# A change to a kernel

A Trainium2 kernel in raw Bass. Each change is traced through the code before it is run; then its result is given, and at the end why.

## The inputs

From the reference program:

~~~python
kernel_name = 'mk_xattn_ffn_d1_seqx_r8_5e5ba4'
~~~

The reference program's inputs, by name, type and shape:

~~~text
x: float32 [4, 256, 256]
ctx_512: float32 [4, 256, 64]
L0_xattn_Wq: float32 [64, 64]
L0_xattn_Wk: float32 [64, 64]
L0_xattn_gamma_raw: float32 []
L0_ffn_gate_w: float32 [256, 8]
L0_ffn_fc1_w: float32 [8, 256, 256]
L0_ffn_fc1_b: float32 [8, 256]
L0_ffn_fc2_w: float32 [8, 256, 256]
L0_ffn_fc2_b: float32 [8, 256]
L0_ffn_alpha: float32 [8]
~~~

## The kernel

This version passes the check below. Parts that the changes do not touch are left out, as marked.

~~~python
from contextlib import ExitStack
from math import erf, exp, pi
from concourse import mybir
P = 128
ALU = mybir.AluOpType
ACT = mybir.ActivationFunctionType
AX = mybir.AxisListType
F32 = mybir.dt.float32
# ... lines 9 to 22 stand in the diff
def normal_density(z):
    return exp(-z * z / 2) / (2 * pi) ** 0.5
def normal_quantile(share):
    low, high = -8.0, 8.0
    for _ in range(60):
        middle = (low + high) / 2
        if (1 + erf(middle / 2 ** 0.5)) / 2 < share:
            low = middle
        else:
            high = middle
    return low
def small_columns(experts, chunks):
    return [("gamma", 1), ("alpha", experts), ("gate_w", chunks * experts), ("b1", experts * chunks),
            ("identity", P), ("expert", experts), ("above", 8 * ROUNDS), ("split", 2)]
def xattn_moe_program(nc, x, attn, small, w, b2, out):
    HID = x.shape[2]
    D = attn.shape[0]
    TOKENS = attn.shape[1] - 2 * D
    EXPERTS = w.shape[1]
    N = HID
    BATCHES = TOKENS // N
    TILES = N // P
    CH = HID // P
    STEPS = BATCHES * EXPERTS
    SIM_SCALE = 1.0 / ((D // HEADS) ** 0.5 * HEADS)
    TOP_K = max(1, int(N * TOP_K_RATIO))
    ALL_ROUNDS = (TOP_K + 7) // 8
    LAST = (TOP_K - 1) % 8
    WINDOW = 8 * ROUNDS
    MIDDLE = TOP_K - (WINDOW + 1) / 2
    Z = normal_quantile(1 - (MIDDLE + 0.5) / N)
    SIGMA = (pi / 2) ** 0.5 / N ** 2
    PER_COUNT = DAMPING * SIGMA / (N * normal_density(Z))
    with ExitStack() as ctx:
        def sb(name, shape, dt=F32):
            return ctx.enter_context(nc.sbuf_tensor(name, shape, dt))
        def bank(name):
            return ctx.enter_context(nc.psum_tensor(name, [P, 512], F32))
        def sem(name):
            return ctx.enter_context(nc.semaphore(name))
        attn_sb = sb("attn_sb", [D, 2 * D + TOKENS])
        wq_sb, wk_sb, ctx_sb = attn_sb[:, 0:D], attn_sb[:, D:2 * D], attn_sb[:, 2 * D:]
        x_sb = sb("x_sb", [P, BATCHES, TILES, HID])
# ... lines 66 to 71 left out
        gamma_sb, alpha_sb, ident_sb, iota_sb, above_sb, split_sb = (
            cut[n] for n in ("gamma", "alpha", "identity", "expert", "above", "split"))
        gate_sb = cut["gate_w"].rearrange("p (c e) -> p c e", c=CH)
        b1_sb = cut["b1"].rearrange("p (e c) -> p e c", c=CH)
        w_sb = sb("w_sb", [P, EXPERTS, 2, CH, HID])
# ... lines 77 to 80 left out
        gate_parts = sb("gate_parts", [P, CH, 2, EXPERTS], F32R)
        w_hi = sb("w_hi", [P, EXPERTS, 2, CH, HID], F32R)
        w_lo = sb("w_lo", [P, EXPERTS, 2, CH, HID], F32R)
        m_sb = sb("m_sb", [D, D])
        u_sb = sb("u_sb", [D, TOKENS])
        sim = sb("sim", [P, BATCHES, TILES, N])
        act_waste = sb("act_waste", [P, TILES, N])
        row_sum = sb("row_sum", [P, BATCHES, TILES])
        spread = sb("spread", [P, BATCHES, TILES])
        neg_mean = sb("neg_mean", [P, TILES])
        neg_guess = sb("neg_guess", [P, BATCHES, TILES])
        signs = sb("signs", [P, BATCHES, TILES])
        off = sb("off", [P, TILES])
        guess = sb("guess", [P, TILES])
        above = sb("above", [P, TILES, N])
        count = sb("count", [P, TILES])
        few = sb("few", [P, TILES])
        missed = sb("missed", [P, TILES])
        ones = sb("ones", [P, 1])
        any_missed = sb("any_missed", [1, BATCHES])
        left = sb("left", [P, TILES, N])
        top = sb("top", [P, TILES, WINDOW])
        top8 = sb("top8", [P, TILES, 8])
        chosen = sb("chosen", [P, TILES, WINDOW])
        threshold = sb("threshold", [P, TILES])
        half = sb("half", [P, BATCHES, TILES, N])
# ... lines 107 to 121 stand in the diff
        xt_lo = sb("xt_lo", [P, 2, CH, N], F32R)
        logits = sb("logits", [P, TILES, EXPERTS])
        logits_t = sb("logits_t", [2 * EXPERTS, N])
        best = sb("best", [P, TILES, 8])
        best_at = sb("best_at", [P, TILES, 8], U32)
        best_f = sb("best_f", [P, TILES, 2])
        gap = sb("gap", [P, TILES])
        gap_th = sb("gap_th", [P, TILES])
        score = sb("score", [P, TILES, 2])
# ... lines 131 to 133 left out
        comb_hi = sb("comb_hi", [PARTS * EXPERTS, N], F32R)
        comb_parts = sb("comb_parts", [PARTS * EXPERTS, N], F32R)
        h_act = sb("h_act", [P, 2, CH, N])
        h_hi = sb("h_hi", [P, LAG + 1, CH, N], F32R)
        h_lo = sb("h_lo", [P, LAG + 1, CH, N], F32R)
        acc = sb("acc", [P, 2, TILES, HID])
        p_h = [bank("p_h0"), bank("p_h1")]
        p_y = [bank("p_y0"), bank("p_y1")]
        p_s = bank("p_s")
        p_a = bank("p_a")
        p_x = bank("p_x")
        def y_bank(s, t):
            return p_s if s == STEPS - 1 and t == 1 else p_y[s % 2]
        XT_BANKS = (p_x, p_a)
        p_g = bank("p_g")
        def tiled(b):
            return b[:, :].rearrange("p (t n) -> p t n", t=TILES)
        attn_in = sem("attn_in")
        ctx_in = sem("ctx_in")
        x_in = [sem("x_in0"), sem("x_in_rest")]
        small_in = sem("small_in")
        b2_in = sem("b2_in")
        w_in = [sem(f"w_in{e}") for e in range(EXPERTS)]
        out_done = [sem(f"out_done{b}") for b in range(BATCHES)]
        m_ready = sem("m_ready")
# ... lines 159 to 165 stand in the diff
        gam_th = sem("gam_th")
        gam_ready = sem("gam_ready")
        sig_th = sem("sig_th")
        sig_ready = sem("sig_ready")
        spread_ready = sem("spread_ready")
        mean_ready = sem("mean_ready")
        guess_ready = sem("guess_ready")
        signs_ready = sem("signs_ready")
        off_ready = sem("off_ready")
        counted = sem("counted")
        missed_ready = sem("missed_ready")
        missed_sum = sem("missed_sum")
        missed_known = sem("missed_known")
        search = sem("search")
        search_all = [sem(f"search_all{b}") for b in range(BATCHES)]
        chosen_ready = sem("chosen_ready")
        masked = sem("masked")
        masked_t = sem("masked_t")
        ln1_stats = sem("ln1_stats")
        ln1_agg = sem("ln1_agg")
        better_ready = sem("better_ready")
# ... lines 187 to 192 stand in the diff
        base_sum = sem("base_sum")
# ... lines 194 to 200 stand in the diff
        xt_hi_ready = sem("xt_hi_ready")
        xt_lo_ready = sem("xt_lo_ready")
        gate_hi_ready = sem("gate_hi_ready")
        gate_lo_ready = sem("gate_lo_ready")
        logits_t_ready = sem("logits_t_ready")
        logits_t_copied = sem("logits_t_copied")
        logits_ready = sem("logits_ready")
        gating = sem("gating")
        gap_ready = sem("gap_ready")
# ... lines 210 to 217 left out
        const_set = sem("const_set")
        w_hi_early = sem("w_hi_early")
        w_hi_ready = sem("w_hi_ready")
        w_lo_ready = [[sem(f"w_lo_ready{e}_{j}") for j in range(2)] for e in range(EXPERTS)]
        h_ready = sem("h_ready")
        h_act_ready = sem("h_act_ready")
        h_hi_ready = sem("h_hi_ready")
        h_lo_ready = sem("h_lo_ready")
        h_lo_last = sem("h_lo_last")
        y_ready = sem("y_ready")
        y_added = sem("y_added")
        block = ctx.enter_context(nc.Block())
        COMB_T = p_g[0:PARTS * EXPERTS, 0:N]
# ... lines 231 to 237 stand in the diff
            if b == 0 and t:
                engine.wait_ge(sim0_copied, TILES - 1)
            else:
                engine.wait_ge(sim_copied, sim_count(b, t) if b else 1)
        @block.sync
# ... lines 243 to 252 stand in the diff
                    sp.dma_start(b2_sb[:], b2).then_inc(b2_in, 16)
                if e == 3:
                    sp.dma_start(x_sb[:, 1:].rearrange("p b t n -> p (b t) n"), x[:, TILES:]).then_inc(x_in[1], 16)
            for b in range(BATCHES - 1):
                sp.wait_ge(y_added, (b + 1) * EXPERTS)
                sp.dma_start(out[:, b * TILES:(b + 1) * TILES], acc[:, b % 2]).then_inc(out_done[b], 16)
            for t in range(TILES):
                b = BATCHES - 1
                sp.wait_ge(y_added, STEPS + t)
                sp.dma_start(out[:, b * TILES + t], acc[:, b % 2, t]).then_inc(out_done[b], 16)
            for b in range(BATCHES):
                sp.wait_ge(out_done[b], 16 if b < BATCHES - 1 else 16 * TILES)
        @block.tensor
        def _(pe):
            def u_of(b):
# ... lines 268 to 291 stand in the diff
                u_of(0)
                sim_of(0)
# ... lines 294 to 302 stand in the diff
                    pe.wait_ge(masked, b * TILES + r + 1)
                    for t in range(TILES):
                        last = nc.tensor.transpose(tiled(p_a)[:, t, r * P:(r + 1) * P],
                                                   half[:, b, r, t * P:(t + 1) * P], ident_sb)
                last.then_inc(masked_t, 1)
            def transpose_xn(b):
                pe.wait_ge(x1_ready, (b + 1) * TILES)
                if b:
                    pe.wait_ge(xt_lo_ready, b * CH)
                for t in range(TILES):
                    pe.wait_ge(xn_ready, b * TILES + t + 1)
# ... lines 314 to 318 left out
            def gate(b):
# ... lines 320 to 323 left out
                for n, (v, k) in enumerate((v, k) for v in (xt_hi, xt_lo) for k in range(CH)):
                    last = nc.tensor.matmul(LOGITS_T, gate_parts[:, k].rearrange("p j e -> p (j e)"),
# ... lines 326 to 338 left out
                                               comb[:, b, t].rearrange("p j e -> p (j e)"), ident_sb)
                last.then_inc(comb_tr, 1)
            def bias_sums(b):
                pe.wait_ge(comb_parts_ready, b + 1)
                if b == 0:
                    pe.wait_ge(b2_parts_ready, 1)
                else:
                    pe.wait_ge(b2_added, b)
                for t in range(TILES):
# ... lines 348 to 358 stand in the diff
                    pe.wait_ge(w_lo_ready[e][0], 1)
                if s >= 2:
                    pe.wait_ge(h_act_ready, s - 1)
                else:
                    pe.wait_ge(sim_copied, sim_count(BATCHES - 1, TILES - 1))
                trio = [(w_, xt_hi, k) for k in range(CH) for w_ in (w_hi, w_lo)]
                trio += [(w_hi, xt_lo, k) for k in range(CH)]
                for c in range(CH):
                    dst = tiled(p_h[s % 2])[:, c, :]
                    for n, (w_, v, k) in enumerate(trio):
                        if e == 0 and c == 0 and w_ is w_hi:
                            pe.wait_ge(xt_hi_ready if v is xt_hi else xt_lo_ready, b * CH + k + 1)
# ... lines 371 to 373 left out
            def down(s):
                b, e = divmod(s, EXPERTS)
                if b == 0:
                    pe.wait_ge(w_lo_ready[e][1], 1)
# ... lines 378 to 380 left out
                for t in range(TILES):
                    if s == STEPS - 1 and t == 1:
                        pe.wait_ge(b2_added, BATCHES)
                    dst = tiled(y_bank(s, t))[:, t, :]
                    trio = [(v, w_, k) for v, w_ in ((h_hi, w_hi), (h_hi, w_lo), (h_lo, w_hi)) for k in range(CH)]
                    for n, (v, w_, k) in enumerate(trio):
                        if t == 0 and v is h_lo and k == 0 and s < STEPS - 1:
                            pe.wait_ge(h_lo_ready, s + 1)
                        if t == 0 and v is h_lo and s == STEPS - 1:
                            pe.wait_ge(h_lo_last, k + 1)
                        last = nc.tensor.matmul(dst, v[:, s % (LAG + 1), k, t * P:(t + 1) * P], w_[:, e, 1, k, :],
                                                start=n == 0, stop=n == len(trio) - 1)
# ... lines 393 to 402 stand in the diff
                if more and e == 7:
                    transpose_xn(b + 1)
                if s < STEPS:
                    up(s)
                    if e == 0:
                        gate(b)
                    if e == 1:
                        turn_logits(b)
                    if e == 4:
# ... lines 412 to 414 left out
                if more and e == 2:
                    sum_missed(b + 1)
# ... lines 417 to 421 left out
        def _(act):
            def u_copy(b):
                act.wait_ge(u_ready, b + 1)
                nc.scalar.activation(u_sb[:, b * N:(b + 1) * N], U_BANKS[b][0:D, 0:N], ACT.Copy,
                                     scale=SIM_SCALE).then_inc(u_copied, 1)
            def sim_copy(b):
                for t in range(TILES if b else 1):
                    act.wait_ge(sim_ready, (b + 1) * TILES if b else 1)
                    nc.scalar.activation(sim[:, b, t], tiled(SIM_BANKS[b][t])[:, t, :], ACT.Copy,
                                         accum_out=row_sum[:, b, t:t + 1]).then_inc(sim_copied, 1)
            def spread_of(b):
                for t in range(TILES):
                    wait_for_sim(act, b, t)
                    nc.scalar.activation(act_waste[:, t], sim[:, b, t], ACT.Abs, scale=-float(N),
                                         bias=row_sum[:, b, t:t + 1],
                                         accum_out=spread[:, b, t:t + 1]).then_inc(spread_ready, 1)
            def signs_of(b):
                for t in range(TILES):
                    act.wait_ge(guess_ready, b * TILES + t + 1)
                    nc.scalar.activation(act_waste[:, t], sim[:, b, t], ACT.Sign, bias=neg_guess[:, b, t:t + 1],
                                         accum_out=signs[:, b, t:t + 1]).then_inc(signs_ready, 1)
            def sigmoid(b):
                nc.scalar.activation(half[:, b], sim[:, b], ACT.Tanh, scale=0.5).then_inc(sig_th, 1)
# ... lines 445 to 447 left out
                nc.scalar.activation(half[:, b], half[:, b], ACT.Identity, scale=gam[:, 1:2],
                                     bias=gam[:, 1:2]).then_inc(sig_ready, 1)
            def weight_hi(e):
                act.wait_ge(w_in[e], 16)
                nc.scalar.activation(w_hi[:, e], w_sb[:, e], ACT.Copy).then_inc(w_hi_ready, 1)
            def xt_hi_of(b):
                if b >= 2:
                    act.wait_ge(h_ready, (b - 1) * EXPERTS)
                for k in range(CH):
                    act.wait_ge(xn_t, b * CH + k + 1)
                    nc.scalar.activation(xt_hi[:, b % 2, k], XT_BANKS[k][:, 0:N], ACT.Copy).then_inc(xt_hi_ready, 1)
            def gelu(s):
# ... lines 460 to 463 left out
                for c in range(CH):
                    last = nc.scalar.activation(h_act[:, s % 2, c], tiled(p_h[s % 2])[:, c, :], ACT.Gelu,
                                                bias=b1_sb[:, e, c:c + 1])
                last.then_inc(h_act_ready, 1)
            def hidden_hi(s):
                act.wait_ge(h_act_ready, s + 1)
                if s > LAG:
                    act.wait_ge(y_ready, s - LAG)
                nc.scalar.activation(h_hi[:, s % (LAG + 1)], h_act[:, s % 2], ACT.Copy).then_inc(h_hi_ready, 1)
            def comb_hi_of(b):
                act.wait_ge(comb_tr, b + 1)
                nc.scalar.activation(comb_hi[:], COMB_T, ACT.Copy).then_inc(comb_hi_ready, 1)
            nc.scalar.preload_act_table(ACT.Gelu)
# ... lines 477 to 502 stand in the diff
                more = b + 1 < BATCHES
                if e == 7 and more:
                    xt_hi_of(b + 1)
                gelu(s)
                if e == 0:
# ... lines 508 to 513 stand in the diff
                if e == 2 and more:
                    sigmoid(b + 1)
                if e == 4:
                    comb_hi_of(b)
                if e == 5 and b + 2 < BATCHES:
                    spread_of(b + 2)
                if e == 7 and b + 2 < BATCHES:
                    signs_of(b + 2)
# ... lines 522 to 534 stand in the diff
            def base(b):
                pool.wait_ge(ln1_mul, b + 1)
                for t in range(TILES):
                    last = nc.gpsimd.tensor_scalar(x_sb[:, b, t], x_sb[:, b, t], mul1[:, b, t:t + 1],
                                                   add1[:, b, t:t + 1], ALU.mult, ALU.add)
                last.then_inc(base_ready, 1)
            def add_masked(b):
                pool.wait_ge(masked, (b + 1) * TILES)
                pool.wait_ge(base_ready, b + 1)
                nc.gpsimd.tensor_tensor(x_sb[:, b], x_sb[:, b], half[:, b], ALU.add).then_inc(base_sum, 1)
            def hidden_lo(s):
                pool.wait_ge(h_hi_ready, s + 1)
                if s > LAG:
                    pool.wait_ge(y_ready, s - LAG)
                nc.gpsimd.tensor_tensor(h_lo[:, s % (LAG + 1)], h_act[:, s % 2], h_hi[:, s % (LAG + 1)],
                                        ALU.subtract).then_inc(h_lo_ready, 1)
# ... lines 551 to 571 stand in the diff
                    base(b + 1)
                if more and e == 3:
                    add_masked(b + 1)
                if more and e == 5:
                    rstd(veps2, rstd2, b + 1, ln2_veps, ln2_rstd)
                if s == 5:
                    weight_lo(DVE_SPLITS[0], matrices=(1,))
                if s == 7:
# ... lines 580 to 595 stand in the diff
                    dve.wait_ge(y_ready, s - LAG)
# ... lines 597 to 604 stand in the diff
                nc.vector.scalar_tensor_tensor(add1[:, b, :], mv1[:, b, :, 0], gam[:, 3:4], rstd1[:, b, :], ALU.mult,
                                               ALU.mult).then_inc(ln1_mul, 1)
            def gamma_terms():
                dve.wait_ge(gam_th, 1)
                nc.vector.tensor_scalar(gam[:, 1:2], gam[:, 0:1], 0.125, 0.125, ALU.mult, ALU.add)
# ... lines 610 to 626 stand in the diff
                                        accum_out=row_sum[:, 0, t:t + 1]).then_inc(sim0_copied, 1)
            def mean(b, t):
                wait_for_sim(dve, b, t)
                nc.vector.tensor_scalar(neg_mean[:, t:t + 1], row_sum[:, b, t:t + 1], -1.0 / N, None,
                                        ALU.mult).then_inc(mean_ready, 1)
# ... lines 632 to 672 stand in the diff
                    tile_before()
                    step_of_tile(nc.vector.max(top[:, t, 8 * r:8 * r + 8], left[:, t]))
            def drop_eight(r):
                for t in range(TILES):
                    tile_before()
                    step_of_tile(nc.vector.match_replace(left[:, t], top[:, t, 8 * r:8 * r + 8], left[:, t], REPLACED))
            def choose(b):
                for t in range(TILES):
                    dve.wait_ge(search, steps[0] - TILES + 1 + t)
                    nc.vector.scalar_tensor_tensor(chosen[:, t], above_sb, count[:, t:t + 1], top[:, t, :],
                                                   ALU.is_equal, ALU.mult,
                                                   accum_out=threshold[:, t:t + 1]).then_inc(chosen_ready, 1)
            def know_missed(b):
                dve.wait_ge(missed_sum, b + 1)
                nc.vector.tensor_reduce(any_missed[:, b:b + 1], p_a[0:1, 0:TILES], AX.X, ALU.add).then_inc(
                    missed_known, 1)
            def search_everything(b):
                dve.wait_ge(search, steps[0])
                n = 0
                for r in range(ALL_ROUNDS):
                    last_round = r == ALL_ROUNDS - 1
                    for t in range(TILES):
                        if n >= TILES:
                            dve.wait_ge(search_all[b], n - TILES + 1)
                        nc.vector.max(top[:, t, 0:8] if last_round else top8[:, t],
                                      left[:, t] if r else sim[:, b, t]).then_inc(search_all[b], 1)
                        n += 1
                    for t in range(TILES):
                        if last_round:
                            nc.vector.memset(count[:, t:t + 1], TOP_K - 1 - LAST).then_inc(search_all[b], 1)
                        else:
                            dve.wait_ge(search_all[b], n - TILES + 1)
                            nc.vector.match_replace(left[:, t], top8[:, t], left[:, t] if r else sim[:, b, t],
                                                    REPLACED).then_inc(search_all[b], 1)
                        n += 1
                dve.wait_ge(search_all[b], n)
            def search_again_if_missed(b):
                dve.wait_ge(missed_known, b + 1)
                rows = nc.vector.value_load(any_missed[0:1, b:b + 1].bitcast(I32))
                with nc.vector.If(rows > 0):
                    search_everything(b)
            def mask(b):
# ... lines 715 to 721 stand in the diff
                for t in range(TILES):
                    dve.wait_ge(masked, b * TILES + t + 1)
                    last = nc.vector.tensor_tensor(x_sb[:, b, t], x_sb[:, b, t], half[:, b, t], ALU.add)
                last.then_inc(base_sum, 1)
            def residual(b):
                dve.wait_ge(masked_t, b + 1)
                dve.wait_ge(base_sum, b + 1)
# ... lines 729 to 735 stand in the diff
                    dve.wait_ge(xn_t, b * CH)
                for t in range(TILES):
                    nc.vector.tensor_scalar(xn[:, t], x1[:, b, t], mv2[:, b, t, 0:1], rstd2[:, b, t:t + 1],
                                            ALU.subtract, ALU.mult).then_inc(xn_ready, 1)
            def xt_lo_of(b):
                for k in range(CH):
                    dve.wait_ge(xt_hi_ready, b * CH + k + 1)
                    nc.vector.tensor_tensor(xt_lo[:, b % 2, k], XT_BANKS[k][:, 0:N], xt_hi[:, b % 2, k],
                                            ALU.subtract).then_inc(xt_lo_ready, 1)
# ... lines 745 to 750 left out
            def top2(b):
                dve.wait_ge(logits_ready, b + 1)
                step(nc.vector.tensor_reduce(logits[:], LOGIT_PARTS.rearrange("p t j e -> p t e j"), AX.X, ALU.add))
# ... lines 754 to 757 left out
                nc.vector.tensor_tensor(gap[:], best[:, :, 0], best[:, :, 1], ALU.subtract).then_inc(gap_ready, 1)
# ... lines 759 to 762 left out
            def combine(b):
# ... lines 764 to 769 left out
                step(nc.vector.tensor_scalar(score[:, :, 0], gap_th[:], 0.5, 0.5, ALU.mult, ALU.add))
                step(nc.vector.tensor_scalar(score[:, :, 1], gap_th[:], -0.5, 0.5, ALU.mult, ALU.add))
                settle()
                step(nc.vector.tensor_tensor(picked[:], picked[:], score[:].unsqueeze(3).to_broadcast(by_rank),
                                             ALU.mult))
                settle()
                step(nc.vector.tensor_tensor(weight[:], picked[:, :, 0], picked[:, :, 1], ALU.add))
                settle()
                nc.vector.tensor_tensor(comb[:, b], weight[:].unsqueeze(2).to_broadcast(by_part),
                                        alpha_sb.unsqueeze(1).unsqueeze(1).to_broadcast(by_part),
                                        ALU.mult).then_inc(comb_ready, 1)
                dve.wait_ge(comb_ready, b + 1)
            def comb_parts_of(b):
# ... lines 783 to 785 left out
                nc.vector.scalar_tensor_tensor(comb_parts[:], comb_hi[:], split_sb[0:PARTS * EXPERTS, 0:1], COMB_T,
                                               ALU.mult, ALU.add).then_inc(comb_parts_ready, 1)
            def b2_parts_of():
                dve.wait_ge(b2_hi_ready, 1)
                nc.vector.scalar_tensor_tensor(b2_parts[:], b2_hi[:], split_sb[0:PARTS * EXPERTS, 1:2], b2_sb[:],
                                               ALU.mult, ALU.add).then_inc(b2_parts_ready, 1)
            def add_biases(b):
                dve.wait_ge(b2_ready, b + 1)
                dve.wait_ge(y_added, b * EXPERTS + B2_AFTER + 1)
                nc.vector.tensor_tensor(acc[:, b % 2], acc[:, b % 2], tiled(p_s), ALU.add).then_inc(b2_added, 1)
            def add_expert(s):
# ... lines 797 to 804 left out
                for t in range(TILES):
                    if s == STEPS - 1:
                        dve.wait_ge(y_ready, s + 1 + t)
                    so_far = acc[:, b % 2, t] if e else x1[:, b, t]
                    last = nc.vector.scalar_tensor_tensor(acc[:, b % 2, t], tiled(y_bank(s, t))[:, t, :],
                                                          comb[:, b, t, 0, e:e + 1], so_far, ALU.mult, ALU.add)
                    if t == TILES - 1 or s == STEPS - 1:
                        last.then_inc(y_added, 1)
            def guesses(b):
                for t in range(TILES):
# ... lines 815 to 839 stand in the diff
            know_missed(0)
            drop_eight(1)
            search_again_if_missed(0)
            take_eight(2)
            choose(0)
            mask(0)
            add_masked(0)
            residual(0)
# ... lines 848 to 850 left out
            ln1(1)
            b2_parts_of()
            weight_lo(DVE_SPLITS[0])
            for s in range(STEPS + LAG):
# ... lines 855 to 871 left out
                if more and e == 2:
                    take_eight(1)
                    know_missed(nxt)
                    ln1_affine(nxt)
# ... lines 876 to 881 left out
                if s == 4:
                    weight_lo(DVE_SPLITS[1])
# ... lines 884 to 891 left out
                if e == EXPERTS - 1 and nxt + 1 < BATCHES:
                    guesses(nxt + 1)
                    ln1(nxt + 1)
# ... lines 895 to 900 left out
def kernel(x, ctx_512, L0_xattn_Wq, L0_xattn_Wk, L0_xattn_gamma_raw, L0_ffn_gate_w, L0_ffn_fc1_w, L0_ffn_fc1_b,
# ... lines 902 to 905 left out
    B, S, H = x.shape
# ... lines 907 to 909 left out
    def rows(w):
# ... lines 911 to 914 left out
    parts = {
# ... lines 916 to 922 left out
        "above": repeated(max(1, int(S * TOP_K_RATIO)) - 1 - np.arange(8 * ROUNDS)),
    }
    arrays = {
        "x": np.asarray(x).reshape(T, P, H).transpose(1, 0, 2),
        "attn": np.concatenate([np.asarray(L0_xattn_Wq), np.asarray(L0_xattn_Wk),
                                np.asarray(ctx_512).reshape(B * S, -1).T], axis=1),
        "small": np.concatenate([parts[name] for name, _ in small_columns(E, C)], axis=1),
        "w": np.stack([rows(L0_ffn_fc1_w), rows(L0_ffn_fc2_w)], axis=2),
# ... lines 931 to 940 left out
~~~

## The check

Each version is built for the chip and then run in the instruction-level simulator with its race detector on. The run must end, and the outputs must be finite and agree with the reference within bounds. A version can fail by a data race, a semaphore race, a deadlock, NaN or inf, wrong values, a read of memory that it has not written, or a refusal by the build. The simulator fills memory that was never written with NaN and refuses most reads of bytes that still belong to an earlier tile.

## Change 1, to the kernel above

~~~diff
--- before.py
+++ after.py
@@ -9,14 +9,17 @@
 F32R = mybir.dt.float32r
 U32 = mybir.dt.uint32
 I32 = mybir.dt.int32
+BF16 = mybir.dt.bfloat16
 TOP_K_RATIO = 0.3
 HEADS = 4
 LN_EPS = 1e-5
 REPLACED = -3.0e38
 ROUNDS = 3
 DAMPING = 0.8
-EARLY = 1
-BEFORE_LN2 = 4
+POOL_HI = 2
+WARM_FIRST = 9
+WARM_BEFORE_MASK = 14
+WARM_BEFORE_XN = 18
 DVE_SPLITS = (6, 7)
 B2_AFTER = 4
 LAG = 2
@@ -107,15 +110,16 @@
         gam = sb("gam", [P, 4])
         stats = sb("stats", [P, TILES, 6])
         mv1 = sb("mv1", [P, BATCHES, TILES, 2])
-        veps1 = sb("veps1", [P, BATCHES, TILES])
         rstd1 = sb("rstd1", [P, BATCHES, TILES])
         mul1 = sb("mul1", [P, BATCHES, TILES])
         add1 = sb("add1", [P, BATCHES, TILES])
         stats2 = sb("stats2", [P, TILES, 6])
         mv2 = sb("mv2", [P, BATCHES, TILES, 2])
+        rstd2 = sb("rstd2", [P, BATCHES, TILES])
+        veps1 = sb("veps1", [P, BATCHES, TILES])
         veps2 = sb("veps2", [P, BATCHES, TILES])
-        rstd2 = sb("rstd2", [P, BATCHES, TILES])
         neg_half = sb("neg_half", [P, TILES])
+        warm = sb("warm", [P, N], BF16)
         x1 = sb("x1", [P, BATCHES, TILES, HID])
         xn = sb("xn", [P, TILES, HID])
         xt_hi = sb("xt_hi", [P, 2, CH, N], F32R)
@@ -159,7 +163,7 @@
         m_copied = sem("m_copied")
         u_ready = sem("u_ready")
         u_copied = sem("u_copied")
-        u_mid_copied = sem("u_mid_copied")
+        warm_set = sem("warm_set")
         sim_ready = sem("sim_ready")
         sim_copied = sem("sim_copied")
         sim0_copied = sem("sim0_copied")
@@ -187,6 +191,7 @@
         few_ready = sem("few_ready")
         b2_added = sem("b2_added")
         ln1_veps = sem("ln1_veps")
+        ln2_veps = sem("ln2_veps")
         ln1_rstd = sem("ln1_rstd")
         ln1_mul = sem("ln1_mul")
         base_ready = sem("base_ready")
@@ -194,7 +199,6 @@
         x1_ready = sem("x1_ready")
         ln2_stats = sem("ln2_stats")
         ln2_agg = sem("ln2_agg")
-        ln2_veps = sem("ln2_veps")
         ln2_rstd = sem("ln2_rstd")
         xn_ready = sem("xn_ready")
         xn_t = sem("xn_t")
@@ -231,7 +235,7 @@
         LOGITS_T = p_g[0:2 * EXPERTS, 0:N]
         LOGIT_PARTS = p_g[:, N:N + TILES * 2 * EXPERTS].rearrange("p (t j e) -> p t j e", t=TILES, j=2)
         U_BANKS = (p_a, p_x, p_y[0], p_y[1])
-        SIM_BANKS = ((p_s, p_h[0]), (p_h[1],) * TILES, (p_g,) * TILES, (p_s,) * TILES)
+        SIM_BANKS = ((p_s, p_h[0]), (p_h[1],) * TILES, (p_g,) * TILES, (p_y[0],) * TILES)
         def sim_count(b, t):
             return 1 + (b - 1) * TILES + t + 1
         def wait_for_sim(engine, b, t):
@@ -243,10 +247,10 @@
         def _(sp):
             first = 2 * D + N
             sp.dma_start(attn_sb[:, 0:first], attn[:, 0:first]).then_inc(attn_in, 16)
+            sp.dma_start(x_sb[:, 0], x[:, 0:TILES]).then_inc(x_in[0], 16)
+            sp.dma_start(attn_sb[:, first:], attn[:, first:]).then_inc(ctx_in, 16)
             sp.dma_start(small_sb[:], small).then_inc(small_in, 16)
-            sp.dma_start(x_sb[:, 0], x[:, 0:TILES]).then_inc(x_in[0], 16)
             sp.dma_start(w_sb[:, 0], w[:, 0]).then_inc(w_in[0], 16)
-            sp.dma_start(attn_sb[:, first:], attn[:, first:]).then_inc(ctx_in, 16)
             for e in range(1, EXPERTS):
                 sp.dma_start(w_sb[:, e], w[:, e]).then_inc(w_in[e], 16)
                 if e == 1:
@@ -268,24 +272,24 @@
                 nc.tensor.matmul(U_BANKS[b][0:D, 0:N], m_sb[:], ctx_sb[:, b * N:(b + 1) * N], start=True,
                                  stop=True).then_inc(u_ready, 1)
             def sim_of(b):
-                if b in (0, BATCHES - 1):
-                    pe.wait_ge(u_copied, 1 if b == 0 else 2)
-                else:
-                    pe.wait_ge(u_mid_copied, b)
-                if b == BATCHES - 1:
-                    pe.wait_ge(sim_copied, 1)
+                pe.wait_ge(u_copied, b + 1)
                 for t in range(TILES):
                     n0 = b * N + t * P
                     nc.tensor.matmul(tiled(SIM_BANKS[b][t])[:, t, :], u_sb[:, n0:n0 + P],
                                      ctx_sb[:, b * N:(b + 1) * N], start=True, stop=True).then_inc(sim_ready, 1)
             def sum_missed(b):
-                pe.wait_ge(missed_ready, b + 1)
+                pe.wait_ge(missed_ready, (b + 1) * TILES)
                 if b == 0:
                     pe.wait_ge(u_copied, 1)
                 else:
                     pe.wait_ge(xt_lo_ready, b * CH)
                 nc.tensor.matmul(p_a[0:1, 0:TILES], ones[:], missed[:], start=True, stop=True).then_inc(missed_sum, 1)
+            def keep_warm(products):
+                for _ in range(products):
+                    nc.tensor.matmul(p_y[1][:, 0:N], warm[:, 0:P], warm[:], start=True, stop=True)
             def similarities():
+                pe.wait_ge(warm_set, 1)
+                keep_warm(WARM_FIRST)
                 pe.wait_ge(attn_in, 16)
                 nc.tensor.matmul(p_g[0:D, 0:D], wq_sb, wk_sb, start=True, stop=True).then_inc(m_ready, 1)
                 pe.wait_ge(m_copied, 1)
@@ -294,9 +298,9 @@
                 pe.wait_ge(ctx_in, 16)
                 for b in range(1, BATCHES):
                     u_of(b)
-                for b in range(1, BATCHES):
-                    if b == BATCHES - 1:
-                        sum_missed(0)
+                sim_of(1)
+                sum_missed(0)
+                for b in range(2, BATCHES):
                     sim_of(b)
             def transpose_masked(b):
                 for r in range(TILES):
@@ -348,11 +352,6 @@
                     last = nc.tensor.matmul(tiled(p_s)[:, t, :], comb_parts[:, t * P:(t + 1) * P], b2_parts[:],
                                             start=True, stop=True)
                 last.then_inc(b2_ready, 1)
-            def keep_busy(products):
-                pe.wait_ge(w_lo_ready[0][0], 1)
-                pe.wait_ge(u_copied, 2)
-                for _ in range(products):
-                    nc.tensor.matmul(p_y[1][:, 0:N], w_hi[:, 0, 0, 0, 0:P], w_hi[:, 0, 0, 0, :], start=True, stop=True)
             def up(s):
                 b, e = divmod(s, EXPERTS)
                 if b == 0:
@@ -393,10 +392,12 @@
                     if t == TILES - 1 or s == STEPS - 1:
                         last.then_inc(y_ready, 1)
             similarities()
+            pe.wait_ge(u_copied, BATCHES)
+            keep_warm(WARM_BEFORE_MASK)
             transpose_masked(0)
-            keep_busy(12)
+            keep_warm(WARM_BEFORE_XN)
             transpose_xn(0)
-            keep_busy(3)
+            keep_warm(3)
             for s in range(STEPS + LAG):
                 b, e = divmod(s, EXPERTS)
                 more = b + 1 < BATCHES
@@ -477,26 +478,24 @@
             act.wait_ge(m_ready, 1)
             nc.scalar.activation(m_sb[:], p_g[0:D, 0:D], ACT.Copy).then_inc(m_copied, 1)
             u_copy(0)
-            act.wait_ge(small_in, 16)
-            nc.scalar.activation(gam[:, 0:1], gamma_sb, ACT.Tanh, scale=0.5).then_inc(gam_th, 1)
             sim_copy(0)
             spread_of(0)
             signs_of(0)
-            u_copy(BATCHES - 1)
-            weight_hi(EARLY)
+            act.wait_ge(small_in, 16)
+            nc.scalar.activation(gam[:, 0:1], gamma_sb, ACT.Tanh, scale=0.5).then_inc(gam_th, 1)
+            for b in range(1, BATCHES):
+                u_copy(b)
             sigmoid(0)
-            weight_hi(EARLY + 1)
-            nc.scalar.activation(gate_parts[:, :, 0], gate_sb, ACT.Copy).then_inc(gate_hi_ready, 1)
+            weight_hi(POOL_HI)
             for b in range(1, BATCHES):
                 sim_copy(b)
-                weight_hi(EARLY + 1 + b)
-            weight_hi(EARLY + BATCHES + 1)
+            nc.scalar.activation(gate_parts[:, :, 0], gate_sb, ACT.Copy).then_inc(gate_hi_ready, 1)
+            weight_hi(POOL_HI + 1)
             spread_of(1)
             act.wait_ge(b2_in, 16)
             nc.scalar.activation(b2_hi[:], b2_sb[:], ACT.Copy).then_inc(b2_hi_ready, 1)
             xt_hi_of(0)
-            for e in range(EARLY + BATCHES + 2, EXPERTS):
-                weight_hi(e)
+            weight_hi(POOL_HI + 2)
             signs_of(1)
             for s in range(STEPS):
                 b, e = divmod(s, EXPERTS)
@@ -508,6 +507,8 @@
                     act.wait_ge(logits_t_ready, b + 1)
                     nc.scalar.activation(logits_t[:], LOGITS_T, ACT.Copy).then_inc(logits_t_copied, 1)
                 hidden_hi(s)
+                if POOL_HI + 3 + s < EXPERTS:
+                    weight_hi(POOL_HI + 3 + s)
                 if e == 1:
                     act.wait_ge(gap_ready, b + 1)
                     nc.scalar.activation(gap_th[:], gap[:], ACT.Tanh, scale=0.5).then_inc(gap_th_ready, 1)
@@ -522,13 +523,16 @@
         @block.gpsimd
         def _(pool):
             def rstd(veps, rs, b, veps_ready, ready):
-                pool.wait_ge(veps_ready, b + 1)
+                pool.wait_ge(veps_ready, (b + 1) * TILES)
                 nc.gpsimd.tensor_tensor(rs[:, b, :], veps[:, b, :], neg_half[:], ALU.pow).then_inc(ready, 1)
+            def weight_hi(e):
+                pool.wait_ge(w_in[e], 16)
+                nc.gpsimd.tensor_copy(w_hi[:, e], w_sb[:, e]).then_inc(w_hi_early, 1)
             def weight_lo(e, matrices=(0, 1)):
-                if e < EARLY:
+                if e < POOL_HI:
                     pool.wait_ge(w_hi_early, e + 1)
                 else:
-                    pool.wait_ge(w_hi_ready, e - EARLY + 1)
+                    pool.wait_ge(w_hi_ready, e - POOL_HI + 1)
                 for j in matrices:
                     nc.gpsimd.tensor_tensor(w_lo[:, e, j], w_sb[:, e, j], w_hi[:, e, j],
                                             ALU.subtract).then_inc(w_lo_ready[e][j], 1)
@@ -551,21 +555,28 @@
             nc.gpsimd.memset(neg_half[:], -0.5).then_inc(const_set, 1)
             nc.gpsimd.memset(ones[:], 1.0).then_inc(const_set, 1)
             pool.wait_ge(const_set, 2)
+            weight_hi(0)
             rstd(veps1, rstd1, 0, ln1_veps, ln1_rstd)
+            weight_lo(0)
             base(0)
-            for e in range(BEFORE_LN2):
-                weight_lo(e)
+            weight_hi(1)
+            weight_lo(1)
             pool.wait_ge(gate_hi_ready, 1)
             nc.gpsimd.tensor_tensor(gate_parts[:, :, 1], gate_sb, gate_parts[:, :, 0], ALU.subtract).then_inc(
                 gate_lo_ready, 1)
+            pool.wait_ge(base_sum, 1)
+            weight_lo(2, matrices=(0,))
             rstd(veps2, rstd2, 0, ln2_veps, ln2_rstd)
-            for e in range(BEFORE_LN2, DVE_SPLITS[0]):
-                weight_lo(e)
+            pool.wait_ge(xn_ready, TILES)
+            weight_lo(2, matrices=(1,))
+            weight_lo(3)
             for s in range(STEPS):
                 b, e = divmod(s, EXPERTS)
                 more = b + 1 < BATCHES
                 if s < STEPS - 1:
                     hidden_lo(s)
+                if s < 2:
+                    weight_lo(4 + s)
                 if more and e == 0:
                     rstd(veps1, rstd1, b + 1, ln1_veps, ln1_rstd)
                 if more and e == 2:
@@ -580,16 +591,26 @@
                     weight_lo(DVE_SPLITS[1], matrices=(1,))
         @block.vector
         def _(dve):
-            def moments(rows, stats_, mv, veps, stats_ready, agg_ready, veps_ready, b, rows_ready=None):
-                for t in range(TILES):
-                    if rows_ready is not None:
-                        dve.wait_ge(rows_ready, b * TILES + t + 1)
-                    nc.vector.bn_stats(stats_[:, t, :], rows[:, b, t]).then_inc(stats_ready, 1)
-                for t in range(TILES):
-                    dve.wait_ge(stats_ready, b * TILES + t + 1)
-                    nc.vector.bn_aggr(mv[:, b, t, :], stats_[:, t, :]).then_inc(agg_ready, 1)
-                dve.wait_ge(agg_ready, (b + 1) * TILES)
-                nc.vector.tensor_scalar(veps[:, b, :], mv[:, b, :, 1], LN_EPS, None, ALU.add).then_inc(veps_ready, 1)
+            def ln1_moments(b, t):
+                dve.wait_ge(x_in[min(b, 1)], 16)
+                nc.vector.bn_stats(stats[:, t, :], x_sb[:, b, t]).then_inc(ln1_stats, 1)
+            def ln2_moments(b, t):
+                dve.wait_ge(x1_ready, b * TILES + t + 1)
+                nc.vector.bn_stats(stats2[:, t, :], x1[:, b, t]).then_inc(ln2_stats, 1)
+            def ln1_gather(b, t):
+                dve.wait_ge(ln1_stats, b * TILES + t + 1)
+                nc.vector.bn_aggr(mv1[:, b, t, :], stats[:, t, :]).then_inc(ln1_agg, 1)
+            def ln1_variance(b, t):
+                dve.wait_ge(ln1_agg, b * TILES + t + 1)
+                nc.vector.tensor_scalar(veps1[:, b, t:t + 1], mv1[:, b, t, 1:2], LN_EPS, None,
+                                        ALU.add).then_inc(ln1_veps, 1)
+            def ln2_gather(b, t):
+                dve.wait_ge(ln2_stats, b * TILES + t + 1)
+                nc.vector.bn_aggr(mv2[:, b, t, :], stats2[:, t, :]).then_inc(ln2_agg, 1)
+            def ln2_variance(b, t):
+                dve.wait_ge(ln2_agg, b * TILES + t + 1)
+                nc.vector.tensor_scalar(veps2[:, b, t:t + 1], mv2[:, b, t, 1:2], LN_EPS, None,
+                                        ALU.add).then_inc(ln2_veps, 1)
             def hidden_lo(s):
                 for k in range(CH):
                     dve.wait_ge(h_hi_ready, s + 1)
@@ -597,8 +618,12 @@
                     nc.vector.tensor_tensor(h_lo[:, s % (LAG + 1), k], h_act[:, s % 2, k], h_hi[:, s % (LAG + 1), k],
                                             ALU.subtract).then_inc(h_lo_last, 1)
             def ln1(b):
-                dve.wait_ge(x_in[min(b, 1)], 16)
-                moments(x_sb, stats, mv1, veps1, ln1_stats, ln1_agg, ln1_veps, b)
+                for t in range(TILES):
+                    ln1_moments(b, t)
+                for t in range(TILES):
+                    ln1_gather(b, t)
+                for t in range(TILES):
+                    ln1_variance(b, t)
             def ln1_affine(b):
                 dve.wait_ge(ln1_rstd, b + 1)
                 nc.vector.tensor_scalar(mul1[:, b, :], rstd1[:, b, :], gam[:, 2:3], 1.0, ALU.mult, ALU.add)
@@ -610,17 +635,10 @@
                 nc.vector.tensor_scalar(gam[:, 2:3], gam[:, 0:1], -0.5, 0.5, ALU.mult, ALU.add)
                 nc.vector.tensor_scalar(gam[:, 3:4], gam[:, 0:1], 0.5, -0.5, ALU.mult, ALU.add).then_inc(gam_ready, 1)
                 dve.wait_ge(gam_ready, 1)
-            def weight_hi(e):
-                dve.wait_ge(w_in[e], 16)
-                nc.vector.tensor_copy(w_hi[:, e], w_sb[:, e]).then_inc(w_hi_early, 1)
             def weight_lo(e):
-                dve.wait_ge(w_hi_ready, e - EARLY + 1)
+                dve.wait_ge(w_hi_ready, e - POOL_HI + 1)
                 nc.vector.tensor_tensor(w_lo[:, e, 0], w_sb[:, e, 0], w_hi[:, e, 0],
                                         ALU.subtract).then_inc(w_lo_ready[e][0], 1)
-            def u_copy(b):
-                dve.wait_ge(u_ready, b + 1)
-                nc.vector.tensor_scalar(u_sb[:, b * N:(b + 1) * N], U_BANKS[b][0:D, 0:N], SIM_SCALE, None,
-                                        ALU.mult).then_inc(u_mid_copied, 1)
             def sim_copy(t):
                 dve.wait_ge(sim_ready, t + 1)
                 nc.vector.tensor_scalar(sim[:, 0, t], tiled(SIM_BANKS[0][t])[:, t, :], 1.0, None, ALU.mult, ALU.add,
@@ -632,41 +650,46 @@
             def first_guess(b, t):
                 dve.wait_ge(mean_ready, b * TILES + t + 1)
                 dve.wait_ge(spread_ready, b * TILES + t + 1)
-                nc.vector.scalar_tensor_tensor(neg_guess[:, b, t:t + 1], spread[:, b, t:t + 1], -Z * SIGMA,
-                                               neg_mean[:, t:t + 1], ALU.mult, ALU.add).then_inc(guess_ready, 1)
+                nc.vector.tensor_scalar(neg_guess[:, b, t:t + 1], spread[:, b, t:t + 1], -Z * SIGMA,
+                                        neg_mean[:, t:t + 1], ALU.mult, ALU.add).then_inc(guess_ready, 1)
             def better_guess(b, t):
                 dve.wait_ge(signs_ready, b * TILES + t + 1)
-                nc.vector.scalar_tensor_tensor(off[:, t:t + 1], signs[:, b, t:t + 1], N - 2 * MIDDLE,
-                                               spread[:, b, t:t + 1], ALU.add, ALU.mult).then_inc(off_ready, 1)
+                nc.vector.tensor_scalar(off[:, t:t + 1], signs[:, b, t:t + 1], N - 2 * MIDDLE,
+                                        spread[:, b, t:t + 1], ALU.add, ALU.mult).then_inc(off_ready, 1)
                 dve.wait_ge(off_ready, b * TILES + t + 1)
-                nc.vector.scalar_tensor_tensor(guess[:, t:t + 1], off[:, t:t + 1], PER_COUNT / 2,
-                                               neg_guess[:, b, t:t + 1], ALU.mult,
-                                               ALU.subtract).then_inc(better_ready, 1)
+                nc.vector.tensor_scalar(guess[:, t:t + 1], off[:, t:t + 1], PER_COUNT / 2,
+                                        neg_guess[:, b, t:t + 1], ALU.mult,
+                                        ALU.subtract).then_inc(better_ready, 1)
             def count_above(b, t):
                 dve.wait_ge(better_ready, b * TILES + t + 1)
                 nc.vector.tensor_scalar(above[:, t], sim[:, b, t], guess[:, t:t + 1], None, ALU.is_ge, ALU.add,
                                         accum_out=count[:, t:t + 1]).then_inc(counted, 1)
             def flag_few(b):
-                dve.wait_ge(counted, (b + 1) * TILES)
-                nc.vector.tensor_scalar(few[:], count[:], TOP_K - WINDOW, None, ALU.is_lt).then_inc(few_ready, 1)
+                for t in range(TILES):
+                    dve.wait_ge(counted, b * TILES + t + 1)
+                    nc.vector.tensor_scalar(few[:, t:t + 1], count[:, t:t + 1], TOP_K - WINDOW, None,
+                                            ALU.is_lt).then_inc(few_ready, 1)
             def flag_missed(b):
-                dve.wait_ge(few_ready, b + 1)
                 if b:
                     dve.wait_ge(missed_sum, b)
-                nc.vector.scalar_tensor_tensor(missed[:], count[:], TOP_K, few[:], ALU.is_ge, ALU.add).then_inc(
-                    missed_ready, 1)
+                for t in range(TILES):
+                    dve.wait_ge(few_ready, b * TILES + t + 1)
+                    nc.vector.tensor_scalar(missed[:, t:t + 1], count[:, t:t + 1], TOP_K, few[:, t:t + 1],
+                                            ALU.is_ge, ALU.add).then_inc(missed_ready, 1)
             steps = [0]
             def step_of_tile(ins):
                 steps[0] += 1
                 ins.then_inc(search, 1)
             def tile_before():
                 dve.wait_ge(search, steps[0] - TILES + 1)
+            def sim_of_tile(b, t):
+                return sim[:, b, t] if b else tiled(SIM_BANKS[0][t])[:, t, :]
             def drop_above(b):
                 for t in range(TILES):
                     dve.wait_ge(counted, b * TILES + t + 1)
                     if t == TILES - 1:
                         flag_missed(b)
-                    step_of_tile(nc.vector.scalar_tensor_tensor(left[:, t], above[:, t], REPLACED, sim[:, b, t],
+                    step_of_tile(nc.vector.scalar_tensor_tensor(left[:, t], above[:, t], REPLACED, sim_of_tile(b, t),
                                                                 ALU.mult, ALU.add))
             def take_eight(r):
                 for t in range(TILES):
@@ -715,7 +738,7 @@
                 dve.wait_ge(sig_ready, b + 1)
                 for t in range(TILES):
                     dve.wait_ge(chosen_ready, b * TILES + t + 1)
-                    nc.vector.scalar_tensor_tensor(half[:, b, t], sim[:, b, t], threshold[:, t:t + 1],
+                    nc.vector.scalar_tensor_tensor(half[:, b, t], sim_of_tile(b, t), threshold[:, t:t + 1],
                                                    half[:, b, t], ALU.is_ge, ALU.mult).then_inc(masked, 1)
             def add_masked(b):
                 dve.wait_ge(base_ready, b + 1)
@@ -729,7 +752,12 @@
                 for t in range(TILES):
                     nc.vector.tensor_tensor(x1[:, b, t], x_sb[:, b, t], tiled(p_a)[:, t, :], ALU.add).then_inc(
                         x1_ready, 1)
-                moments(x1, stats2, mv2, veps2, ln2_stats, ln2_agg, ln2_veps, b, x1_ready)
+                for t in range(TILES):
+                    ln2_moments(b, t)
+                for t in range(TILES):
+                    ln2_gather(b, t)
+                for t in range(TILES):
+                    ln2_variance(b, t)
             def normalise(b):
                 dve.wait_ge(ln2_rstd, b + 1)
                 if b:
@@ -815,25 +843,25 @@
                     mean(b, t)
                 for t in range(TILES):
                     first_guess(b, t)
-            ln1(0)
-            gamma_terms()
-            ln1_affine(0)
-            for e in range(EARLY):
-                weight_hi(e)
-            mean(0, 0)
+            nc.vector.memset(warm[:], 1.0).then_inc(warm_set, 1)
             for t in range(1, TILES):
                 sim_copy(t)
+            for t in range(TILES):
                 mean(0, t)
-            first_guess(0, 0)
-            u_copy(1)
-            for t in range(1, TILES):
+            for t in range(TILES):
+                ln1_moments(0, t)
                 first_guess(0, t)
-            u_copy(2)
+            for t in range(TILES):
+                ln1_gather(0, t)
+            for t in range(TILES):
+                ln1_variance(0, t)
             for t in range(TILES):
                 better_guess(0, t)
                 count_above(0, t)
             flag_few(0)
+            gamma_terms()
             drop_above(0)
+            ln1_affine(0)
             take_eight(0)
             drop_eight(0)
             take_eight(1)
~~~

### Trace

1. Hunks in order.
- Constants: BF16 and three WARM counts are added, POOL_HI = 2 replaces EARLY = 1, and BEFORE_LN2 goes.
- Tensors: veps1 and rstd2 move, and `warm` [P, N] bf16 is new.
- Semaphores: warm_set replaces u_mid_copied, and ln2_veps moves.
- SIM_BANKS[3] goes from p_s to p_y[0].
- SP: the loads of x_sb[:, 0] and the rest of attn move earlier.
- PE: sim_of waits on u_copied b + 1, sum_missed waits on missed_ready (b + 1) * TILES, keep_warm replaces keep_busy, and sum_missed(0) moves between sim_of(1) and sim_of(2).
- ACT: all four u_copy calls run here, and weight_hi is reordered from POOL_HI.
- Pool: it takes weight_hi(0) and (1), and the weight_lo order changes.
- DVE: moments are split per tile, flags become per tile, sim_of_tile reads PSUM for batch 0, and the start-up sequence is reordered, with gamma_terms and ln1_affine(0) placed after flag_few and drop_above.

2. Sizes. `tiled` splits 512 columns by TILES and up() writes N = 256 columns, so N = HID = 256 and TILES = CH = 2. `sim_count(b, t)` runs to 1 + 4 + 2 = 7 for b = 3, so BATCHES = 4 matches the four U_BANKS.

3. Is p_y[0] free for sim_of(3)? u_of(2) wrote it and u_copy(2) reads it. `pe.wait_ge(u_copied, b + 1)` is 4 for b = 3, after all copies. down(0) reuses the bank later, behind up(0) with `pe.wait_ge(sim_copied, sim_count(BATCHES - 1, TILES - 1))` = 7. That wait closes it.

4. Does keep_warm collide in p_y[1]? The first burst precedes u_of(3) on the PE queue, and matmuls complete in program order. The second burst follows `pe.wait_ge(u_copied, BATCHES)`, so ACT has finished its read. The operand `warm` is written by a DVE memset with warm_set, which PE waits for. A bf16 product into an fp32 bank is legal.

5. PSUM reads through sim_of_tile: p_s for tile 0 and p_h[0] for tile 1. Each instruction has one PSUM tensor input: `above` is SBUF in drop_above, and `half` is SBUF in mask. ACT's read of p_s ends before sim_copied 1, which mean(0, 0) waits for, so the two engines do not meet in that bank. p_h[0] is next written by up(0), behind `xt_hi_ready`, which follows xn and so mask(0). p_s is next written by bias_sums(0) behind comb_parts_ready, also after mask(0). The copied values equal the PSUM values, because the scale is applied in u.

6. Start-up deadlock? ACT runs sim_copy(0), spread_of(0), signs_of(0), tanh, then u_copy(1). signs_of needs guess_ready 1 and 2, which DVE raises after spread_ready and x_in[0]. PE's sim_of(1) needs u_copied 2, and sum_missed(0) needs missed_ready 2, raised inside drop_above(0) at t = 1. No cycle appears there. Pool waits on gate_hi_ready, which ACT raises after sim_copy(3); that in turn needs sum_missed(0), which needs nothing from Pool.

7. Weight counts. ACT's w_hi_ready counts experts from 2: three before the loop, then expert 5 + s in the loop. Pool's weight_lo(4) wants 3 and weight_lo(5) wants 4. DVE's weight_lo(6) before its loop wants 5, reached in ACT's s = 1 after hidden_hi(1). On the printed lines up(0), gate(0) and up(1) need no DVE loop work; some waits of gate and gelu are left out. ACT's gap_ready wait stands after weight_hi(6). No cycle is seen.

8. Moment counts: `(b + 1) * TILES` for veps matches one increment per tile. few_ready and missed_ready are likewise two per batch. The scalar_tensor_tensor calls turned into tensor_scalar use an immediate and a [P, 1] pointer scalar, both fp32, with the same arithmetic.

9. Now the waits that went with the moved DVE block. ln1_affine contains `dve.wait_ge(ln1_rstd, b + 1)`. Pool raises ln1_rstd in rstd, after `pool.wait_ge(const_set, 2)`, hence after both memsets. Does anything rely on that edge? sum_missed(0) does: `nc.tensor.matmul(p_a[0:1, 0:TILES], ones[:], missed[:], ...)` reads `ones`, written by `nc.gpsimd.memset(ones[:], 1.0).then_inc(const_set, 1)`. PE has no const_set wait there.

10. The old chain: memset, const_set 2, Pool rstd, ln1_rstd, DVE ln1_affine(0), then flag_missed on DVE, missed_ready, PE. In the new order DVE runs flag_few(0), gamma_terms(), drop_above(0) with flag_missed inside, and only then ln1_affine(0). missed_ready therefore rises without passing ln1_rstd.

11. Is another path from Pool to that matmul present? DVE's waits up to flag_missed are sim_ready (PE), sim_copied (ACT), sim0_copied, mean_ready, x_in[0] (SP), spread_ready and signs_ready (ACT), the ln1 statistics, better_ready, counted, few_ready and gam_th (ACT). ACT's waits up to u_copy(1) are m_ready, u_ready, sim_ready, sim0_copied, guess_ready and small_in. PE's are warm_set, attn_in, m_copied, u_copied, ctx_in and missed_ready. SP's three leading loads wait for nothing. None originates at Pool. These stretches are printed in full for the path in question.

12. The overview of the Trainium skill says that engines run in parallel and are synchronised only through semaphores. So the PE read of `ones` and Pool's write are unordered. In time the memset is early and the value would probably be 1.0, but an early clock is no ordering, and a race detector looks for the missing edge.

13. Other users of the constants: neg_half is read by Pool itself, after its wait. Later sum_missed(b) calls come after ln1_affine(0) on DVE, through xt_lo_ready, and are ordered.

14. Weighing: banks, counts and operands close. The remaining fault is the lost transitive order between the memset of `ones` and the matmul of sum_missed(0), present on every schedule as an absent edge. A read of unwritten `ones` is only possible on a very late Pool. The forecast is that the race detector reports a data race on `ones`.

Verdict before the run: it fails with a data race (chance of passing: 8 in 100).

### Result

The version failed with a data race.

~~~text
RaceCondition: Single-core race (core 0)
READ(ones) without proper synchronization with prior op WRITE(ones) which is Pool instruction #6, but this READ is only synchronized with Pool instructions through #4.
Prior Instruction I-1556 :  PL Memset out=[dt.float32@ones_set:[[1, 128], [1, 1]]] mode=Const constant=1065353216  update:S[const_set]++1
Current Instruction I-108 :  PE Matmult wait:S[u_copied]>=1 out=[dt.float32@p_a_set:[[512, 1], [1, 2]]] in=[dt.float32@missed_set:[[2, 128], [1, 2]], dt.float32@ones_set:[[1, 128], [1, 1]]] start_tensor_calc=True stop_tensor_calc=True tile_size=(128, 32) tile_position=(0, 0)  update:S[missed_sum]++1
~~~

## Trying a fix

Steps 9 to 11 found it: I-1556, Pool instruction #6, writes `ones`, and I-108 on PE, ordered only through Pool #4, reads it. The repair needs a const_set edge; a wait in sum_missed(0) supplies it without restoring the early ln1_affine(0).

~~~diff
--- before.py
+++ after.py
@@ -281,4 +281,5 @@
                 pe.wait_ge(missed_ready, (b + 1) * TILES)
                 if b == 0:
+                    pe.wait_ge(const_set, 2)
                     pe.wait_ge(u_copied, 1)
                 else:
~~~

const_set reaches 2 only after both Pool memsets, so the first matmul on `ones` and all later ones on the PE queue follow its write. The memsets need nothing from PE in the printed lines, so no cycle arises, and no count changes. The remaining risk is a second missing edge hidden by the early stop, in the reordered start-up or behind left-out lines; the printed waits show none. Chance of passing: 85 in 100.

The patched version passed the check.

The patched version passed the check; it was not run on a chip. The run confirms the missing edge and shows no second fault behind it. The wait cures the fault: `ones` is the second memset, so a count of 2 is the least that covers it. The reordered start-up of change 1 is kept whole, and the overlap given up is that of this matmul, and of what stands behind it on the PE queue, with the Pool memsets. No other printed place needs mending.

## Why change 1 failed

The deciding rule is from the Trainium skill's architecture page: engines synchronise only through semaphores, and unsynchronised access to the same memory is a real hazard. Before the change the lines were protected by chance of placement: `ln1_affine(0)` stood ahead of the flags on DVE and carried Pool's own wait along. A chip has the same missing order. The memset stands early on Pool, so a wrong sum there is unlikely; not run.

The trace in hindsight. Two lists in step 11 are short: it leaves out `off_ready` and `gam_ready`, which DVE waits for and raises itself, and `sim_copied`, which ACT waits for and raises itself by the time of `spread_of(0)`. None of them comes from Pool, so the step's conclusion stands. Steps 9 to 11 decided it and, apart from those two lists, hold: they asked what else had relied on the `ln1_rstd` wait that moved, and checked the waits before the read for a Pool origin.

Recounted: `w_hi_ready` is 3 before the ACT loop, and DVE's `weight_lo(6)` wants 5, met at s = 1, as step 7 says; `sim_count(3, 1)` is 7, as step 2 says.

The patched version, which differs by one wait, settles the doubts on banks, counts and cycles in steps 3 to 8 for this check. Step 7's deadlock reading rested partly on left-out waits of `gate` and `gelu`, as it stated.

To carry over. When a block holding a cross-engine wait is moved later on its engine, list what that wait ordered transitively, constants set once by a third engine included, and check that each access, on any engine, that no longer follows it still has a semaphore path from the access on another engine that it conflicts with.
